# A change to a kernel

A Trainium2 kernel in raw Bass for eight cores. Each change is traced through the code before it is run; then its result is given, and at the end why.

## The inputs

From the reference program:

~~~python
kernel_name = 'mk_macaron_d2_jaxref_r4_1ac6cd'
~~~

The reference program's inputs, by name, type and shape, before any split over the cores:

~~~text
L0_attn_x: float32 [2, 2048, 256]
L0_attn_norm1_w: float32 [256]
L0_attn_norm2_w: float32 [256]
L0_attn_in_proj_w: float32 [1280, 256]
L0_attn_out_proj_w: float32 [256, 256]
L0_attn_fc_w: float32 [1024, 256]
L0_attn_proj_w: float32 [256, 1024]
L0_ffn_gamma: float32 [256]
L0_ffn_beta: float32 [256]
L0_ffn_w_q: float32 [2048, 256]
L0_ffn_keys: float32 [8, 64, 2, 128]
L0_ffn_key_in: float32 [4096, 256]
L0_ffn_key_out: float32 [4096, 256]
L1_attn_wq: float32 [16, 256, 16]
L1_attn_bq: float32 [16, 1, 16]
L1_attn_wk: float32 [16, 256, 16]
L1_attn_bk: float32 [16, 1, 16]
L1_attn_wv: float32 [16, 256, 16]
L1_attn_bv: float32 [16, 1, 16]
L1_attn_wo: float32 [256, 256]
L1_attn_bo: float32 [256]
L1_ffn_gate_W: float32 [256, 8]
L1_ffn_gate_b: float32 [8]
L1_ffn_expert_W: float32 [8, 256, 256]
L1_ffn_expert_b: float32 [8, 256]
~~~

## The kernel

This version passes the check below. Parts that the changes do not touch are left out, as marked.

~~~python
from contextlib import ExitStack
import numpy as np
import concourse.bass as bass
from concourse import mybir
F32 = mybir.dt.float32
F16 = mybir.dt.float16
BF16 = mybir.dt.bfloat16
U32 = mybir.dt.uint32
U16 = mybir.dt.uint16
ALU = mybir.AluOpType
ACT = mybir.ActivationFunctionType
AX_X = mybir.AxisListType.X
P = 128
D = 256
DH = D // P
LN_EPS = 1e-5
def wait_count(eng, sem, count):
    if count > 0:
        eng.wait_ge(sem, count)
# ... lines 20 to 34 left out
    def sb(self, name, shape, dt=F32):
        return self.stack.enter_context(self.nc.sbuf_tensor(f"{self.name}_{name}", shape, dt))
# ... lines 37 to 41 left out
def make_identities(nc, *idents):
    with Chip(nc, "ident") as c:
        zeroed = c.sem("zeroed")
        with nc.Block() as block:
            @block.gpsimd
            def _(pool):
# ... lines 48 to 50 left out
                for m in idents:
                    pool.affine_select(out=m[:], in_=m[:], compare_op=ALU.not_equal, fill=1.0,
                                       base=0, pattern=[[-1, P]], channel_multiplier=1)
def row_statistics(c, st, NT, mean, rstd, var_eps=None, x=None, x_in=None):
# ... lines 55 to 61 left out
    def statistics(dve):
# ... lines 63 to 68 left out
        dve.tensor_tensor(w[0][:], m0, m1, ALU.add)
        dve.tensor_tensor(w[1][:], m0, m1, ALU.subtract)
        dve.tensor_tensor(w[2][:], v0, v1, ALU.add)
# ... lines 72 to 74 left out
        dve.tensor_scalar(w[2][:], w[2][:], 1.0 / D, LN_EPS, ALU.mult, ALU.add)
        dve.drain()
        dve.scalar_tensor_tensor(out=w[1][:], in0=w[3][:], scalar=0.25, in1=w[2][:],
                                 op0=ALU.mult, op1=ALU.add).then_inc(var_ready, 1)
# ... lines 79 to 88 left out
def newton(dve, r, v, tmp):
# ... lines 90 to 93 left out
    dve.tensor_scalar(tmp, tmp, -0.5, 1.5, ALU.mult, ALU.add)
# ... lines 95 to 97 left out
def peer_ffn(nc, name, x, st, ident, ident16, NALL, NT, w, yT_dram, keys_dram, x_in=None):
    gamma, beta, w_q, keysT, key_inT, key_out = w
    H, K, NK, KD = 8, 8, 64, 128
    NE = NK * NK
    NJ = NE // P
    JG = 4
    NG = NJ // JG
    HK = H * K
    S = 2 * H * NK
    HM = P // 4
    MQ = P // 2 // NG
    WS = 4096.0
    KS = 64.0
# ... lines 111 to 114 left out
    with Chip(nc, name) as c:
        SPLIT_KEYS = x_in is not None
        keyin = c.sb("keyin", [P, 2, DH * NE], F16)
        keyout = c.sb("keyout", [P, 2, NJ * D], F16)
        wcp = c.sb("wcp", [P, 2, DH, S], F16)
        shift = c.sb("shift", [P, S], F16)
        shift_rows = c.sb("shift_rows", [P, P], F16)
        RT = LEAD + 1
        yTp = c.sb("yTp", [P, RT, 2, DH, P], F16)
# ... lines 124 to 128 left out
        PIECE = NJ * D // PIECES
        assert DH * NE == NJ * D
        def piece_of(buf, part, i):
            return buf[:, part, i * PIECE:(i + 1) * PIECE]
        KEYS = tuple((buf, which, part) for which, buf in enumerate((keyin, keyout)) for part in range(2))
        with Chip(nc, name + "a") as a:
            mean, rstd = a.sb("mean", [P, NALL]), a.sb("rstd", [P, NALL])
            wq = a.sb("wq", [P, 2 * H, D])
            kT = a.sb("kT", [P, 2 * H, NK])
            gb = a.sb("gb", [P, 2, DH])
            RY = 4
            y = a.sb("y", [P, RY, 2, D])
            yT = a.sb("yT", [P, RY, DH, 2, P])
            yTh = a.sb("yTh", [P, RY, 2, DH, 2, P], F16)
            wc = a.sb("wc", [P, DH, S])
            shift_wide, shift_high = a.sb("shift_wide", [P, S]), a.sb("shift_high", [P, S], F16)
# ... lines 145 to 184 left out
            with nc.Block() as block:
                @block.sync
                def _(sp):
# ... lines 188 to 201 left out
                    for buf, which, part in () if SPLIT_KEYS else KEYS:
                        sp.dma_start(buf[:, part, :], keys_dram[which, part]).then_inc(keys_there, 16)
                    for k in range(RY):
                        sp.wait_ge(stored[k], 16 * len(range(k, KEPT, RY)))
                def key_rest(dve, i):
                    dve.wait_ge(key_high, i + 1)
                    dve.scalar_tensor_tensor(out=piece_of(keyin, 1, i), in0=raw[:, i % RAW, :], scalar=KS,
                                             in1=piece_of(keyin, 0, i), op0=ALU.mult, op1=ALU.subtract
                                             ).then_inc(keys_low, 1)
                @block.gpsimd
                def _(pool):
# ... lines 213 to 215 left out
                    for i in range(PAIRS):
                        if i < KEPT:
                            pool.wait_ge(yT_ready, i + 1)
                            pool.tensor_tensor(yTh[:, i % RY, 1], yT[:, i % RY], yTh[:, i % RY, 0], ALU.subtract
                                               ).then_inc(y_low, 1)
                @block.vector
                def _(dve):
                    statistics(dve)
                    def y_pair(i, k):
                        wait_count(dve, transposed, i - RY + 1)
                        for a in range(2):
                            t = 2 * i + a
                            ins = dve.tensor_scalar(y[:, i % RY, a, :], tile_of(x, t), mean[:, one(t)], rstd[:, one(t)],
                                                    ALU.subtract, ALU.mult)
                        ins.then_inc(y_ready, 1)
                    def stats_pair(i, k):
                        dve.wait_ge(yT_ready, i + 1)
                        for h in range(DH):
                            st = bst[:, h, i, :]
                            ins = dve.bn_stats(st, yT[:, i % RY, h, :, :].rearrange("p a n -> p (a n)"))
                        ins.then_inc(stats_done, 1)
# ... lines 237 to 249 left out
                    dve.tensor_scalar(rv[:], mv[:, :, 1], 1e-5, None, ALU.add).then_inc(var_ready, 1)
# ... lines 251 to 259 left out
                    dve.tensor_tensor(xbias[:], gb[:, 1, :], rt[:], ALU.subtract)
                    dve.tensor_scalar(xscale[:], xscale[:], KS, None, ALU.mult)
                    dve.drain()
                    dve.tensor_copy(xbias_wide[:], xbias[:].unsqueeze(2).broadcast_to([P, DH, P])).then_inc(affine_ready, 1)
                    dve.wait_ge(fold_copied, 2 * DH)
                    for h in range(DH):
                        dve.wait_ge(scaled_high, h + 1)
                        dve.scalar_tensor_tensor(out=wcp[:, 1, h, :], in0=wc[:, h, :], scalar=xscale[:, h:h + 1],
                                                 in1=wcp[:, 0, h, :], op0=ALU.mult, op1=ALU.subtract)
                    dve.wait_ge(shift_copied, 2)
                    dve.tensor_tensor(shift[:], shift_wide[:], shift_high[:], ALU.subtract)
# ... lines 271 to 273 left out
                def _(pe):
# ... lines 275 to 282 left out
                    def fold(n):
# ... lines 284 to 288 left out
                        for r in range(H):
                            mm = pe.matmul(psW[:, n % 2, r * NK:(r + 1) * NK], wq[:, half * H + r, hd * P:(hd + 1) * P],
                                           kT[:, half * H + r, :], start=True, stop=True)
# ... lines 292 to 306 left out
                def _(act):
                    root(act)
                    def yT_pair(i, k):
# ... lines 310 to 313 left out
                        if i < KEPT:
                            act.activation(yTh[:, i % RY, 0].rearrange("p h a n -> p (h a n)"), psT[:, i % RY, :], ACT.Copy)
                        act.activation(yT[:, i % RY].rearrange("p h a n -> p (h a n)"), psT[:, i % RY, :], ACT.Copy
                                       ).then_inc(yT_ready, 1)
                        if SPLIT_KEYS:
                            act.wait_ge(keys_in[i % RAW], 16 * (i // RAW + 1))
                            act.activation(piece_of(keyin, 0, i), raw[:, i % RAW, :], ACT.Copy, scale=KS
# ... lines 321 to 323 left out
                    for n, pairs in enumerate(FOLDS):
                        pairs_of(act, FOLDS[n - 1] if n else 2, pairs, yT_pair)
                        act.wait_ge(folded, n + 1)
                        act.activation(wc[:, n // 2, (n % 2) * 512:(n % 2 + 1) * 512], psW[:, n % 2, :],
                                       ACT.Copy).then_inc(fold_copied, 1)
# ... lines 329 to 335 left out
                    for n in range(2):
                        act.wait_ge(shift_done, n + 1)
                        act.activation(shift_high[:, n * 512:(n + 1) * 512], psW[:, n, :], ACT.Copy, scale=KS)
                        act.activation(shift_wide[:, n * 512:(n + 1) * 512], psW[:, n, :], ACT.Copy, scale=KS
                                       ).then_inc(shift_copied, 1)
        with Chip(nc, name + "b") as b:
            sim = b.sb("sim", [P, S])
            top = b.sb("top", [P, 2 * H, K])
            topi = b.sb("topi", [P, 2 * H, K], U32)
            topf = b.sb("topf", [P, K, 2 * H], F16)
            pairs = b.sb("pairs", [P, H * K * K])
            pair = pairs[:].rearrange("p (h a b) -> p h a b", h=H, a=K)
            hot = pairs[:].bitcast(F16).rearrange("p (k n) -> p k n", k=K)
            best = b.sb("best", [P, K, H])
            pick = b.sb("pick", [P, K, H], U16)
            rank = b.sb("rank", [P, 2, HK], U16)
            ixy = b.sb("ixy", [P, 2, HK], F16)
            upper = b.sb("upper", [P, 2, HK], F16)
            expo = b.sb("expo", [P, K, H])
            ex = b.sb("ex", [P, K, H])
# ... lines 356 to 370 stand in the diff
            psO = b.ps("psO", [P, 2, 512])
            psA = b.ps("psA", [P, 2, 512])
            psS = b.ps("psS", [P, 512])
            psX = b.ps("psX", [P, 2, 512])
            psI = b.ps("psI", [P, 1024], F16)
            sims_done, sim_copied, sim_used = (
                b.sem(n) for n in ("sims_done", "sim_copied", "sim_used"))
            expo_ready, ex_ready, cat_ready, cat_turned, catT_ready = (
                b.sem(n) for n in ("expo_ready", "ex_ready", "cat_ready", "cat_turned", "catT_ready"))
            factors_ready, built, A_ready = b.sem("factors_ready"), b.sem("built"), b.sem("A_ready")
# ... lines 381 to 390 left out
                first = sum(n for at, n in SPLITS.items() if at < (t, g))
                return range(first, first + SPLITS.get((t, g), 0) if SPLIT_KEYS else first)
            def run(eng, step):
                for t in range(-LEAD, NT):
                    step(t, t // 2)
            def has(t):
                return 0 <= t < NT
            with nc.Block() as block:
# ... lines 399 to 405 stand in the diff
                            for i in splits(t, g):
                                pool.wait_ge(out_high, i + 1)
                                pool.tensor_tensor(piece_of(keyout, 1, i), G[:, i % RING, :], piece_of(keyout, 0, i),
                                                   ALU.subtract).then_inc(out_low, 1)
                    run(pool, step)
                @block.sync
                def _(sp):
                    def load_out_keys(i):
                        wait_count(sp, out_low, i - RING + 1)
                        src = key_out.rearrange("(c j) d -> c (j d)", j=NJ)
                        sp.dma_start(G[:, i % RING, :], src[:, i * PIECE:(i + 1) * PIECE]).then_inc(out_in[i % RING], 16)
                    def step(t, i, k=None):
# ... lines 418 to 425 left out
                        if SPLIT_KEYS and 0 <= t < len(KEYS):
                            buf, which, part = KEYS[t]
                            if buf is keyout:
                                sp.wait_ge(out_low, PIECES)
                            sp.dma_start(keys_dram[which, part], buf[:, part, :]).then_inc(keys_kept, 16)
# ... lines 431 to 434 left out
                def _(pe):
# ... lines 436 to 450 left out
                    def combine(t, g, k):
# ... lines 452 to 456 left out
                        for j in range(JG):
                            jj = g * JG + j
                            for n, (gp, kp) in enumerate(PASSES):
                                mm = pe.matmul(psX[:, k, 0:D], GP[:, g % RING, gp, j * P:(j + 1) * P],
                                               keyout[:, kp, jj * D:(jj + 1) * D],
                                               start=(jj == 0 and n == 0), stop=(jj == NJ - 1 and n == 2))
                        mm.then_inc(prod_used, 1)
                    def build(u, q):
                        h = q // (NG // 2)
# ... lines 466 to 475 stand in the diff
                        wait_count(pe, sim_copied, 2 * u + s)
                        cols = slice(s * 512, (s + 1) * 512)
                        for h in range(DH):
                            for n, (wp, yp) in enumerate(PASSES):
                                pe.matmul(psS[:], yTp[:, u % RT, yp, h, :], wcp[:, wp, h, cols],
                                          start=(h == 0 and n == 0), stop=False)
                        pe.matmul(psS[:], shift_rows[:], shift[:, cols], start=False, stop=True).then_inc(sims_done, 1)
                    def turn(u):
                        pe.wait_ge(cat_ready, u + 1)
                        wait_count(pe, catT_ready, u)
                        for n in range(NC):
                            mm = pe.transpose(psI[:, n * P:(n + 1) * P], cat[:, n, :, :].rearrange("p s n -> p (s n)"),
# ... lines 488 to 508 left out
                def _(act):
                    def split_high(t, g):
                        for i in splits(t, g):
                            act.wait_ge(out_in[i % RING], 16 * (i // RING + 1))
                            act.activation(piece_of(keyout, 0, i), G[:, i % RING, :], ACT.Copy, scale=KS)
                            act.activation(G[:, i % RING, :], G[:, i % RING, :], ACT.Copy, scale=KS).then_inc(out_high, 1)
                    def high(t, g):
                        act.wait_ge(prod_ready, NG * t + g + 1)
                        wait_count(act, prod_used, NG * t + g - RING + 1)
                        act.activation(GP[:, g % RING, 0, :], G[:, g % RING, :], ACT.Copy).then_inc(high_ready, 1)
                    def step(t, i, k=None):
                        k = t % 2 if k is None else k
                        u = t + LEAD
                        for g in range(NG):
# ... lines 523 to 529 left out
                                               ).then_inc(gelu_done, 1)
                            if g > 0 and has(t):
                                high(t, g - 1)
                            if g == 0 and has(t - 1):
                                high(t - 1, NG - 1)
                            if g == 2 and has(t + 2):
                                v = t + 2
                                act.wait_ge(cat_turned, v + 1)
# ... lines 538 to 544 stand in the diff
                                wait_count(act, prod_ready, NG * t)
                                dst = A[:, 1 - k, :, :].rearrange("p j (s m) -> p j s m", s=2)[:, :, :, g * MQ:(g + 1) * MQ]
                                src = psA[:, g % 2, :].rearrange("p (m s j) -> p j s m", s=2, j=NJ)
                                act.activation(dst, src, ACT.Copy, scale=PS / WS).then_inc(A_ready, 1)
                            if g == 6 and has(t + 3):
                                act.wait_ge(expo_ready, t + 4)
                                act.activation(ex[:], expo[:], ACT.Exp, scale=1 / KS).then_inc(ex_ready, 1)
                            if g in (4, 6) and has(u):
# ... lines 553 to 555 left out
                                act.activation(sim[:, half * 512:(half + 1) * 512], psS[:], ACT.Copy).then_inc(sim_copied, 1)
# ... lines 557 to 559 left out
                def _(dve):
# ... lines 561 to 563 left out
                        if g == 0:
                            dve.wait_ge(A_ready, NG * t + NG)
                        dve.tensor_tensor(G[:, g % RING, :], G[:, g % RING, :],
                                          A[:, k, g * JG:(g + 1) * JG, :].rearrange("p j n -> p (j n)"),
                                          ALU.mult).then_inc(prod_ready, 1)
                    def low(t, g):
                        dve.wait_ge(high_ready, NG * t + g + 1)
                        dve.tensor_tensor(GP[:, g % RING, 1, :], G[:, g % RING, :], GP[:, g % RING, 0, :], ALU.subtract
# ... lines 572 to 593 stand in the diff
                                if r % H == 0:
                                    dve.wait_ge(sim_copied, 2 * u + r // H + 1)
                                dve.max(top[:, r, :], sim[:, r * NK:(r + 1) * NK])
                        elif g == 1:
                            dve.drain()
                            for r in range(2 * H):
                                ins = dve.max_index(topi[:, r, :], top[:, r, :], sim[:, r * NK:(r + 1) * NK])
                            ins.then_inc(sim_used, 1)
                            dve.tensor_tensor(pair, top[:, 0:H, :].unsqueeze(3).broadcast_to([P, H, K, K]),
                                              top[:, H:2 * H, :].unsqueeze(2).broadcast_to([P, H, K, K]), ALU.add)
                        elif g == 2:
                            dve.drain()
                            dve.tensor_copy(topf[:].rearrange("p k r -> p r k"), topi[:])
                            for r in range(H):
                                dve.max(best[:, :, r], pair[:, r, :, :].rearrange("p a b -> p (a b)"))
                        elif g == 3:
                            dve.drain()
                            dve.tensor_tensor(expo[:], best[:], best[:, 0:1, :].broadcast_to([P, K, H]),
                                              ALU.subtract).then_inc(expo_ready, 1)
                            for r in range(H):
                                dve.max_index(pick[:, :, r], best[:, :, r], pair[:, r, :, :].rearrange("p a b -> p (a b)"))
                        elif g == 4:
# ... lines 616 to 619 left out
                            dve.tensor_tensor(hot, rank[:].rearrange("p a n -> p (a n)").unsqueeze(1).broadcast_to([P, K, 2 * HK]),
                                              iota8[:], ALU.is_equal)
                        elif g == 5:
                            hv = hot.rearrange("p k (a r h) -> p (k a) r h", a=2, h=H)
                            of = topf[:].rearrange("p k (a h) -> p (k a) h", a=2).unsqueeze(2).broadcast_to([P, 2 * K, K, H])
                            dve.tensor_tensor(hv, hv, of, ALU.mult)
                        elif g == 6:
                            for width in (K // 2, K // 4):
                                dve.drain()
                                dve.tensor_tensor(hot[:, 0:width], hot[:, 0:width], hot[:, width:2 * width], ALU.add)
                            dve.drain()
                            dve.tensor_tensor(ixy[:].rearrange("p a n -> p (a n)"), hot[:, 0], hot[:, 1], ALU.add)
                            dve.drain()
                            dve.tensor_scalar(upper[:, 0, :], ixy[:, 1, :], float(NJ), None, ALU.is_ge)
                            dve.tensor_scalar(upper[:, 1, :], ixy[:, 1, :], float(NJ), 1.0, ALU.is_ge, ALU.subtract)
                        else:
                            twice = lambda ap: ap.unsqueeze(1).broadcast_to([P, 2, HK])
                            dve.wait_ge(ex_ready, u + 1)
                            dve.tensor_reduce(total[:], ex[:].rearrange("p k h -> p h k"), AX_X, ALU.add)
                            dve.drain()
                            wait_count(dve, cat_turned, u)
# ... lines 641 to 658 stand in the diff
                        xt = tile_of(x, t)
                        dve.scalar_tensor_tensor(out=xt, in0=psX[:, k, 0:D], scalar=0.5 / (PS * KS), in1=xt,
                                                 op0=ALU.mult, op1=ALU.add).then_inc(x_added, 1)
                    def row_stats(t):
                        dve.bn_stats(st[:, t, :], x[:, t, :])
                    def step(t, i, k=None):
                        k = t % 2 if k is None else k
                        for g in range(NG):
# ... lines 667 to 694 left out
def moe_ffn(nc, name, x, st, ident, NT, w, tokens=None, x_stored=None):
    gate_w, gate_b, expert_w, expert_b = w
    E, KTOP = 8, 2
    SCORE_EPS, W_MIN = 1e-4, 0.1
    KS = 512.0
# ... lines 700 to 703 left out
    with Chip(nc, name) as c:
        mean, rstd = c.sb("mean", [P, NT]), c.sb("rstd", [P, NT])
        ew = c.sb("ew", [P, DH, E * D])
        ewp = c.sb("ewp", [P, 2, DH, E * D], F16)
# ... lines 708 to 711 left out
        iota = c.sb("iota", [P, E], U32)
        y = c.sb("y", [P, GT, D])
        yT = c.sb("yT", [P, 2, GT, DH, P])
        yTp = c.sb("yTp", [P, 2, 2, GT, DH, P], F16)
# ... lines 716 to 761 left out
        with nc.Block() as block:
            @block.gpsimd
            def _(pool):
                pool.iota(iota[:], [[1, E]], base=0, channel_multiplier=0).then_inc(consts, 1)
                def step(n, k):
                    for half in range(2 if has(n + 1) else 0):
                        pool.wait_ge(turn_copied, turns_before(n + 1) + half + 1)
                        tiles = slice(2 * half, 2 * half + 2)
                        pool.tensor_tensor(yTp[:, 1 - k, 1, tiles, :, :], yT[:, 1 - k, tiles, :, :],
                                           yTp[:, 1 - k, 0, tiles, :, :], ALU.subtract).then_inc(parts_ready, 1)
# ... lines 772 to 852 left out
            def _(act):
                root(act)
                def copy_tiles(n, half, k):
                    act.wait_ge(turned, turns_before(n) + half + 1)
                    tiles = slice(2 * half, 2 * half + 2)
                    act.activation(yT[:, k, tiles, :, :].rearrange("p a h n -> p (a h n)"), psT[:], ACT.Copy)
                    act.activation(yTp[:, k, 0, tiles, :, :].rearrange("p a h n -> p (a h n)"), psT[:], ACT.Copy
                                   ).then_inc(turn_copied, 1)
                def copy_comb(n):
                    act.wait_ge(turned, turns_of_comb(n) + 1)
                    wait_count(act, bias_done, 2 * n)
                    act.activation(combT[:].rearrange("e a n -> e (a n)"), psT[0:E, :], ACT.Copy
                                   ).then_inc(turn_copied, 1)
                def step(n, k):
# ... lines 867 to 869 left out
                    if n == -1:
                        act.wait_ge(w_in, 16 * (3 + DH))
                        for h in range(DH):
                            act.activation(ewp[:, 0, h, :], ew[:, h, :], ACT.Copy, scale=KS).then_inc(w_high, 1)
# ... lines 874 to 883 left out
            def _(dve):
                statistics(dve)
                def normalise(n):
                    wait_count(dve, turned, turns_before(n - 1) + 2 if n > 0 else 0)
                    for a in range(GT):
                        t = GT * n + a
                        ins = dve.tensor_scalar(y[:, a, :], tile_of(x, t), mean[:, one(t)], rstd[:, one(t)],
                                                ALU.subtract, ALU.mult)
                    ins.then_inc(y_ready, 1)
                def route_scores(n):
# ... lines 894 to 898 left out
                    dve.tensor_tensor(diff[:], score[:], big[:].unsqueeze(2).broadcast_to([P, GT, E]), ALU.subtract
                                      ).then_inc(diff_ready, 1)
                def route_weights(n, k, piece):
                    wide = lambda ap: ap.unsqueeze(2).broadcast_to([P, GT, E])
                    if piece == 0:
                        dve.wait_ge(ex_ready, n + 1)
                        dve.tensor_reduce(total[:], ex[:], AX_X, ALU.add)
# ... lines 906 to 917 left out
                    else:
                        dve.drain()
                        for q in range(KTOP):
                            dve.tensor_tensor(chosen[:, q, :, :], iota[:].unsqueeze(1).broadcast_to([P, GT, E]),
                                              besti[:, :, q:q + 1].broadcast_to([P, GT, E]), ALU.is_equal)
                        dve.tensor_reduce(total[:], two[:], AX_X, ALU.add)
# ... lines 924 to 926 left out
                        dve.tensor_tensor(chosen[:, 0, :, :], chosen[:, 0, :, :], chosen[:, 1, :, :], ALU.add)
# ... lines 928 to 931 left out
                def combine(n, u, k):
                    ep, tp = u % (E // 2), u // (E // 2)
                    for q in range(2):
# ... lines 935 to 938 left out
                        for a in range(2):
                            ta = 2 * tp + a
                            xt = tile_of(x, GT * n + ta)
                            ins = dve.scalar_tensor_tensor(out=xt, in0=psY[:, u % 2, a, q * D:(q + 1) * D],
                                                           scalar=comb[:, k, ta, e:e + 1], in1=xt,
                                                           op0=ALU.mult, op1=ALU.add)
                    ins.then_inc(duo_used, 1)
                def add_bias(n, half):
# ... lines 947 to 950 left out
                    dve.tensor_tensor(xt, psB[:], xt, ALU.add).then_inc(bias_added, 1)
                dve.wait_ge(consts, 1)
                def step(n, k):
                    if n == -1:
                        normalise(0)
                        for h in range(DH):
                            dve.wait_ge(w_high, h + 1)
                            dve.scalar_tensor_tensor(out=ewp[:, 1, h, :], in0=ew[:, h, :], scalar=KS, in1=ewp[:, 0, h, :],
                                                     op0=ALU.mult, op1=ALU.subtract).then_inc(w_split, 1)
# ... lines 960 to 986 left out
def recurrent_block(nc, name, x, st, ident, NT, SEQ, w):
    norm1, norm2, in_projT, out_projT, fcT, projT = w
    HD = 16
    CH = 64
    GT = 4
    SEG = GT * P
    NS = NT // GT
    NC = SEG // CH
# ... lines 995 to 997 left out
    KS = 512.0
    PASSES = ((0, 0), (0, 1), (1, 0))
    RES = float(1.0 / np.sqrt(2.0))
    QEPS = float(np.finfo(np.float32).eps)
    with Chip(nc, name) as c:
# ... lines 1003 to 1011 left out
        wip = c.sb("wip", [P, 2, DH, PARTS * D], F16)
        wfp = c.sb("wfp", [P, 2, DH, F], F16)
        wpp = c.sb("wpp", [P, 2, MF, D], F16)
# ... lines 1015 to 1023 left out
        h1p = c.sb("h1p", [P, 2, DH, SEG], F16)
# ... lines 1025 to 1029 left out
        chunk_end = c.sb("chunk_end", [P, DH, NC])
        prefix_end = c.sb("prefix_end", [P, DH, NC])
        state = c.sb("state", [P, DH, NC + 1])
        x1 = c.sb("x1", [P, GT, D])
        sq = c.sb("sq", [P, D])
        ms, root2, r2, r2t = (c.sb(n, [P, GT]) for n in ("ms", "root2", "r2", "r2t"))
        h2 = c.sb("h2", [P, GT, D])
        h2T = c.sb("h2T", [P, DH, SEG])
        h2p = c.sb("h2p", [P, 2, DH, SEG], F16)
        hidp = c.sb("hidp", [P, 2, MF, SEG], F16)
        PR = 3
# ... lines 1041 to 1080 left out
        with nc.Block() as block:
            @block.gpsimd
            def _(pool):
# ... lines 1084 to 1093 left out
                pool.affine_select(out=hv, in_=hv, compare_op=ALU.is_ge, fill=0.0, base=0,
                                   pattern=[[-HD, P // HD], [0, HD]], channel_multiplier=1).then_inc(consts, 1)
# ... lines 1096 to 1098 left out
                pool.affine_select(out=hv, in_=hv, compare_op=ALU.is_ge, fill=0.0, base=HD - 1,
                                   pattern=[[HD, P // HD], [0, HD]], channel_multiplier=-1).then_inc(consts, 1)
                def low_turned(src, parts, base, done):
                    for half in range(2):
                        cols = slice(2 * half * P, 2 * (half + 1) * P)
                        pool.wait_ge(turn_copied, base + half + 1)
                        pool.tensor_tensor(parts[:, 1, :, cols], src[:, :, cols], parts[:, 0, :, cols], ALU.subtract
                                           ).then_inc(done, 1)
                def step(n, k):
                    if runs(n + 2):
                        low_turned(h1T, h1p, turns_h1(n), h1_parts)
                    if runs(n - 1):
                        low_turned(h2T, h2p, turns_h2(n), h2_parts)
                        for m in range(MF):
                            pool.wait_ge(hid_high, MF * (n - 1) + m + 1)
                            pool.tensor_tensor(hidp[:, 1, m, :], hid[:, m, :], hidp[:, 0, m, :], ALU.subtract
# ... lines 1115 to 1120 left out
            def _(pe):
                pe.wait_ge(consts, 5)
                def turn(src, base, half):
                    wait_count(pe, turn_copied, base + half)
                    for hh in range(DH):
                        for b in range(2):
                            mm = pe.transpose(psT[:, (2 * hh + b) * P:(2 * hh + b + 1) * P],
                                              src[:, 2 * half + b, hh * P:(hh + 1) * P], ident[:])
# ... lines 1129 to 1201 left out
            def _(act):
# ... lines 1203 to 1206 left out
                def copy_turned(dst, parts, base, half):
                    cols = slice(2 * half * P, 2 * (half + 1) * P)
                    src = psT[:].rearrange("p (h n) -> p h n", h=DH)
                    act.wait_ge(turned, base + half + 1)
                    act.activation(dst[:, :, cols], src, ACT.Copy)
                    act.activation(parts[:, 0, :, cols], src, ACT.Copy).then_inc(turn_copied, 1)
                def mean_square(n):
                    act.wait_ge(x1_ready, n + 1)
                    for t in range(GT):
                        if t:
                            act.drain()
                        act.activation(sq[:], x1[:, t, :], ACT.Square, accum_out=ms[:, t:t + 1])
                    act.drain()
                    act.activation(root2[:], ms[:], ACT.Sqrt, bias=r_eps[:], scale=1.0 / D).then_inc(root2_ready, 1)
                def hid_parts_high(n, m):
                    act.wait_ge(emptied, fc_base(n) + m + 1)
                    act.activation(hidp[:, 0, m, :], hid[:, m, :], ACT.Copy).then_inc(hid_high, 1)
                def step(n, k):
                    if runs(n + 1):
                        wait_count(act, mixed_ready, n)
                        for m in range(TILES_P):
# ... lines 1228 to 1231 left out
                            src = psR[:, (proj_base(n) + m) % PR, :]
                            part = "qkvag"[m // DH]
                            if part in "qv":
                                ins = act.activation(dst, src, ACT.Copy, scale=1 / KS)
                            elif part == "k":
                                ins = act.activation(dst, src, ACT.Tanh, scale=1 / KS)
                            elif part == "a":
                                ins = act.activation(dst, src, ACT.Sigmoid, bias=two_bias[:], scale=1 / KS)
                            else:
                                ins = act.activation(dst, src, ACT.Sigmoid, scale=1 / KS)
                            ins.then_inc(emptied, 1)
# ... lines 1243 to 1266 left out
                    if n in (-2, -1):
                        for e, (w, parts) in enumerate(SPLIT):
                            if (e == 0) == (n == -2):
                                act.wait_ge(w_scaled, min(e + 1, 2))
                                act.activation(parts[:, 0, :, :], w, ACT.Copy, scale=KS).then_inc(w_high, 1)
                run(act, step)
            @block.vector
            def _(dve):
                statistics(dve)
                dve.tensor_scalar(t1[:], var_eps[:], -LN_EPS, None, ALU.add)
# ... lines 1277 to 1280 left out
                dve.tensor_scalar(t1[:], t3[:], 1e-6, None, ALU.add).then_inc(sq1_ready, 1)
# ... lines 1282 to 1287 left out
                def scale_weights(w, n, arrived, count):
                    dve.wait_ge(arrived, count)
# ... lines 1290 to 1296 left out
                def normalise(n):
                    wait_count(dve, turned, turns_h1(n - 3) + 2 if n > 0 else 0)
                    for b in range(GT):
                        t = GT * n + b
                        ins = dve.tensor_scalar(y[:, b, :], tile_of(x, t), mean[:, one(t)], scale1[:, one(t)],
                                                ALU.subtract, ALU.mult)
                    ins.then_inc(y_ready, 1)
                def second_norm(n):
                    dve.wait_ge(root2_ready, n + 1)
                    dve.reciprocal(r2[:], root2[:])
                    dve.tensor_scalar(r2t[:], ms[:], 1.0 / D, 1e-6, ALU.mult, ALU.add)
                    dve.drain()
                    newton(dve, r2[:], r2t[:], root2[:])
                    for b in range(GT):
                        ins = dve.tensor_scalar(h2[:, b, :], x1[:, b, :], r2[:, b:b + 1], None, ALU.mult)
                    ins.then_inc(h2_ready, 1)
# ... lines 1313 to 1318 left out
                def recurrence(n, parity):
                    five_of = FIVE[parity]
                    q, k, v, a, g = (five_of[:, part] for part in range(PARTS))
# ... lines 1322 to 1328 left out
                    dve.tensor_scalar(state[:, :, 0], state[:, :, NC], goes_on[:, one(n)], None, ALU.mult)
# ... lines 1330 to 1373 left out
                    dve.tensor_tensor(mixed[:], acc[:], v, ALU.add).then_inc(mixed_ready, 1)
                def finish(n):
# ... lines 1376 to 1378 left out
                    dve.scalar_tensor_tensor(out=xs, in0=psM[:].rearrange("p a n -> p (a n)"), scalar=RES / KS, in1=xs,
                                             op0=ALU.mult, op1=ALU.add).then_inc(mlp_added, 1)
                def first_residual(n):
# ... lines 1382 to 1388 left out
                    dve.scalar_tensor_tensor(out=x1f, in0=psX[:].rearrange("p a n -> p (a n)"), scalar=RES, in1=x1f,
                                             op0=ALU.mult, op1=ALU.add).then_inc(x1_ready, 1)
# ... lines 1391 to 1394 left out
                def split_rest(e):
                    w, parts = SPLIT[e]
                    dve.wait_ge(w_high, e + 1)
                    dve.scalar_tensor_tensor(out=parts[:, 1, :, :], in0=w, scalar=KS, in1=parts[:, 0, :, :],
                                             op0=ALU.mult, op1=ALU.subtract).then_inc(weights_ready, 1)
# ... lines 1400 to 1426 left out
def attention(nc, name, x, st, ident, identb, NB, NOWN, w, q_dram, k_dram, max_dram):
    wqk, bqk, wv, bv, woT, bo = w
    NH, HD = 16, 16
# ... lines 1430 to 1443 left out
    NG = NT // GT
# ... lines 1445 to 1447 left out
    with Chip(nc, name) as c:
        vaug = c.sb("vaug", [P, NH, NB, HD + 1])
        att = c.sb("att", [P, NH, ST, HD])
        with Chip(nc, name + "a") as a:
# ... lines 1452 to 1474 left out
            with nc.Block() as block:
# ... lines 1476 to 1492 left out
                def _(dve):
                    statistics(dve)
                    def normalise(g):
                        wait_count(dve, turned, 2 * (g - 1))
                        for q in range(GT):
                            t = g * GT + q
                            ins = dve.tensor_scalar(y[:, g % 2, q, :], x[:, t, :], mean[:, one(t)], rstd[:, one(t)],
                                                    ALU.subtract, ALU.mult)
                        ins.then_inc(y_ready, 1)
                    def values(g):
                        wide = lambda ap: ap.rearrange("p (n e) -> p n e", n=NH)
                        dve.wait_ge(v_done, g + 1)
                        for t in range(GT):
                            ins = dve.tensor_tensor(vaug[:, :, GT * g + t, 0:HD],
                                                    wide(psV[:, t // 2, (t % 2) * D:(t % 2 + 1) * D]),
                                                    wide(bv_sb[:]), ALU.add)
                        ins.then_inc(v_copied, 1)
# ... lines 1510 to 1583 left out
        with Chip(nc, name + "b") as u_:
# ... lines 1585 to 1596 left out
            SLOTS = 4
            psA = u_.ps("psA", [P, SLOTS, 512])
# ... lines 1599 to 1618 left out
            with nc.Block() as block:
# ... lines 1620 to 1651 left out
                def _(pe):
# ... lines 1653 to 1680 left out
                    def turn_max(v):
                        pe.wait_ge(m_ready, v + 1)
                        slot = free_slot(("max", v))
                        pe.transpose(psA[:, slot, 0:P // 2].bitcast(BF16), mcat[:], identb[:]).then_inc(m_turned, 1)
# ... lines 1685 to 1708 left out
                def _(act):
                    for n in steps:
                        for t in range(ST):
# ... lines 1712 to 1718 left out
                            if t == 1 and runs(n - 1):
                                act.wait_ge(pv_done, ST * n)
                                wait_count(act, o_turned, n - 1)
                                act.activation(oS[:], psO[:], ACT.Copy).then_inc(o_copied, 1)
                @block.vector
                def _(dve):
                    dve.wait_ge(consts, 1)
                    part_of = lambda j: mcat[:, j * ST:(j + 1) * ST]
                    def maxima(v):
# ... lines 1728 to 1738 left out
                        dve.tensor_tensor(part_of(2), mr[:], part_of(1), ALU.subtract).then_inc(m_ready, 1)
                    for n in steps:
                        for t in range(ST):
# ... lines 1742 to 1755 left out
                            if t == T_OUT and runs(n - 1):
# ... lines 1757 to 1759 left out
                                dve.tensor_reduce(osum[:], ov[:, :, 0:HD + 1, :], AX_X, ALU.add).then_inc(slot_read, 1)
# ... lines 1761 to 1765 left out
        with Chip(nc, name + "c") as o:
# ... lines 1767 to 1773 left out
            with nc.Block() as block:
# ... lines 1775 to 1779 left out
                def _(dve):
# ... lines 1781 to 1787 left out
                    for t in range(ST):
                        dve.wait_ge(projected, t + 1)
                        xt = x[:, NB + t, :]
                        dve.tensor_tensor(xt, psY[:, t % 2, 0:D], xt, ALU.add).then_inc(added, 1)
# ... lines 1792 to 1903 left out
    for core in range(CORES):
# ... lines 1905 to 1921 left out
~~~

## The check

Each version is built for the chip and then run in the instruction-level simulator with its race detector on. The run must end, and the outputs must be finite and agree with the reference within bounds. A version can fail by a data race, a semaphore race, a deadlock, NaN or inf, wrong values, a read of memory that it has not written, or a refusal by the build. The simulator fills memory that was never written with NaN and refuses most reads of bytes that still belong to an earlier tile.

## Change 1, to the kernel above

~~~diff
--- before.py
+++ after.py
@@ -356,15 +356,14 @@
             total = b.sb("total", [P, H])
             inv = b.sb("inv", [P, H])
             wt = b.sb("wt", [P, HK])
-            NC = 5
+            NC = 4
+            RUN = 4
             cat = b.sb("cat", [P, NC, 2, HK], F16)
-            catT = b.sb("catT", [P, 2, NC, P // 2], F16)
+            catT = b.sb("catT", [P, 2, NC, P // 2, RUN], F16)
             iota8 = b.sb("iota8", [P, K, 2 * HK], U16)
-            MI = 4
-            MB = HM // MI
-            iota64 = b.sb("iota64", [P, NK, MI], F16)
-            left = b.sb("left", [P, 2, MB, P, MI], F16)
-            right = b.sb("right", [P, 2, 2, MB, 2 * NJ, MI], F16)
+            iota128 = b.sb("iota128", [P, P], F16)
+            left = b.sb("left", [P, 2, HM, P], F16)
+            right = b.sb("right", [P, 2, 2, HM, 2 * NJ], F16)
             A = b.sb("A", [P, 2, NJ, P])
             G = b.sb("G", [P, RING, JG * P])
             GP = b.sb("GP", [P, RING, 2, JG * P], F16)
@@ -399,7 +398,7 @@
                 @block.gpsimd
                 def _(pool):
                     pool.iota(iota8[:], [[1, K], [0, 2 * HK]], base=0, channel_multiplier=0)
-                    pool.iota(iota64[:], [[1, NK], [0, MI]], base=0, channel_multiplier=0,
+                    pool.iota(iota128[:], [[1, P]], base=0, channel_multiplier=0,
                               allow_small_or_imprecise_dtypes=True).then_inc(consts, 1)
                     def step(t, i, k=None):
                         for g in range(NG):
@@ -466,10 +465,10 @@
                         pe.wait_ge(factors_ready, 2 * u + h + 1)
                         wait_count(pe, A_ready, NG * u + q - 1)
                         for n in range(MQ):
-                            mb, mi = divmod((q * MQ + n) % HM, MI)
+                            m = (q * MQ + n) % HM
                             for part in range(2):
-                                mm = pe.matmul(psA[:, q % 2, n * 2 * NJ:(n + 1) * 2 * NJ], left[:, h, mb, :, mi],
-                                               right[:, h, part, mb, :, mi], start=(part == 0), stop=(part == 1))
+                                mm = pe.matmul(psA[:, q % 2, n * 2 * NJ:(n + 1) * 2 * NJ], left[:, h, m, :],
+                                               right[:, h, part, m, :], start=(part == 0), stop=(part == 1))
                         mm.then_inc(built, 1)
                     def similarities(u, s):
                         pe.wait_ge(y_in[u % RT], 16 * (u // RT + 1))
@@ -538,7 +537,9 @@
                                 wait_count(act, factors_ready, 2 * v - 2)
                                 for s in range(2):
                                     src = psI[64 * s:64 * s + 64, 0:NC * P].rearrange("p (n s m) -> p n s m", n=NC, s=2)
-                                    ins = act.activation(catT[64 * s:64 * s + 64, k, :, :], src[:, :, s, :], ACT.Copy)
+                                    ins = act.activation(catT[64 * s:64 * s + 64, k, :, :, :],
+                                                         src[:, :, s, :].unsqueeze(3).broadcast_to([64, NC, P // 2, RUN]),
+                                                         ACT.Copy)
                                 ins.then_inc(catT_ready, 1)
                             if has(t + 1):
                                 act.wait_ge(built, NG * (t + 1) + g + 1)
@@ -572,22 +573,26 @@
                                           ).then_inc(parts_ready, 1)
                     def factors(u, h, stage, k):
                         ms = slice(h * HM, (h + 1) * HM)
-                        count = iota64[:].unsqueeze(1).broadcast_to([P, MB, NK, MI])
-                        def row(n):
-                            return catT[:, k, n, ms].rearrange("p (b i) -> p b i", i=MI).unsqueeze(2).broadcast_to([P, MB, NK, MI])
+                        def cells(ap):
+                            return ap.rearrange("p m (c r) -> p m c r", r=RUN)
+                        def count(width):
+                            return (iota128[:, 0:width].rearrange("p (c r) -> p c r", r=RUN).unsqueeze(1)
+                                    .broadcast_to([P, HM, width // RUN, RUN]))
+                        def row(n, width):
+                            return catT[:, k, n, ms, :].unsqueeze(2).broadcast_to([P, HM, width // RUN, RUN])
                         if stage == 0:
                             dve.wait_ge(catT_ready, u + 1)
                             wait_count(dve, built, NG * (u - 1) + (NG // 2) * (h + 1))
-                            dve.tensor_tensor(left[:, h, :, 0:NK, :], count, row(0), ALU.is_equal)
-                            dve.tensor_tensor(right[:, h, 0], count, row(2), ALU.is_equal)
+                            dve.tensor_tensor(cells(left[:, h]), count(P), row(0, P), ALU.is_equal)
                         elif stage == 1:
-                            dve.tensor_tensor(left[:, h, :, NK:P, :], count, row(1), ALU.is_equal)
+                            dve.tensor_tensor(cells(right[:, h, 0]), count(NK), row(1, NK), ALU.is_equal)
                         elif stage == 2:
                             dve.drain()
-                            dve.tensor_tensor(right[:, h, 1], right[:, h, 0], row(4), ALU.mult)
+                            dve.tensor_tensor(cells(right[:, h, 1]), cells(right[:, h, 0]), row(3, NK), ALU.mult)
                         else:
                             dve.drain()
-                            dve.tensor_tensor(right[:, h, 0], right[:, h, 0], row(3), ALU.mult).then_inc(factors_ready, 1)
+                            dve.tensor_tensor(cells(right[:, h, 0]), cells(right[:, h, 0]), row(2, NK), ALU.mult
+                                              ).then_inc(factors_ready, 1)
                     def picks(u, g):
                         if g == 0:
                             for r in range(2 * H):
@@ -641,18 +646,16 @@
                             dve.reciprocal(inv[:], total[:])
                             dve.scalar_tensor_tensor(out=cat[:, 0, :, :], in0=twice(ixy[:, 0, :]), scalar=2.0,
                                                      in1=twice(upper[:, 0, :]), op0=ALU.mult, op1=ALU.add)
-                            dve.scalar_tensor_tensor(out=cat[:, 2, :, :], in0=upper[:], scalar=-float(NJ),
+                            dve.scalar_tensor_tensor(out=cat[:, 1, :, :], in0=upper[:], scalar=-float(NJ),
                                                      in1=twice(ixy[:, 1, :]), op0=ALU.mult, op1=ALU.add)
-                            dve.drain()
                             weighted = lambda out: dve.scalar_tensor_tensor(
                                 out=out, in0=ex[:], scalar=WS, in1=inv[:].unsqueeze(1).broadcast_to([P, K, H]),
                                 op0=ALU.mult, op1=ALU.mult)
                             weighted(wt[:].rearrange("p (k h) -> p k h", h=H))
                             for n in range(2):
-                                weighted(cat[:, 3, n, :].rearrange("p (k h) -> p k h", h=H))
-                            dve.tensor_scalar(cat[:, 1, :, :], cat[:, 0, :, :], -float(NK), None, ALU.add)
+                                weighted(cat[:, 2, n, :].rearrange("p (k h) -> p k h", h=H))
                             dve.drain()
-                            dve.tensor_tensor(cat[:, 4, :, :], twice(wt[:]), cat[:, 3, :, :], ALU.subtract
+                            dve.tensor_tensor(cat[:, 3, :, :], twice(wt[:]), cat[:, 2, :, :], ALU.subtract
                                               ).then_inc(cat_ready, 1)
                     def add_x(t, k):
                         dve.wait_ge(prod_used, NG * t + NG)
~~~

### Trace

1. Hunks in order.
 - Declarations: `NC` 5→4, new `RUN = 4`; `cat` has 4 rows; `catT` becomes [P,2,4,64,4]; `iota64` becomes `iota128` [P,128]; `left` becomes [P,2,32,128]; `right` becomes [P,2,2,32,64].
 - Pool: the iota fills `iota128` and still increments `consts`.
 - PE `build`: operands indexed by `m` instead of `mb, mi`; `psA` and `built` unchanged.
 - ACT: the copy of `psI` into `catT` repeats each value four times; `catT_ready` unchanged.
 - DVE `factors`: new views; the left side is built in one op at stage 0, the right one-hot moves to stage 1, weights are rows 3 and 2.
 - DVE `picks`, last branch: rows renumbered, the `-NK` row removed, and one `dve.drain()` removed between the index rows and `weighted`.

2. Space. `left` was 2·8·128·4·2 = 16384 B and is 2·32·128·2 = 16384 B. `right` stays 16384 B. `catT` goes 1280→4096 B, `cat` 1280→1024 B, the iota 512→256 B. Net growth is 2304 B per partition. The whole total cannot be formed, because `RING`, `LEAD` and other buffers are left out; the growth is small.

3. Iota. `pattern=[[1, P]]` writes 0..127, all exact in fp16, on every partition. It is the last Pool instruction before the `consts` increment, so the increment belongs to the instruction that writes the new buffer. The DVE's wait on `consts` falls in left-out lines, and its count of increments is unchanged.

4. Left factor. Does one compare over 128 columns equal the two old ones? Row 0 is `2*ix + upper`, from 0 to 127. Formerly columns 64..127 compared 0..63 with that value minus 64. Now column c·4+r compares `iota128[4c+r]` with the same row. For value 70, old column 64+6 = 70 and new column 70 agree. Closed.

5. Right factor. Row 1 is now `-NJ*upper + iy`. For s = 0 it is iy mod 32; for s = 1, `upper` is ge−1 and the value is iy mod 32 + 32. `count(NK)` covers 0..63, so columns s·32+j match `2*NJ` = 64. Row 2 holds the high weight, row 3 the low. Stage 2 multiplies by `row(3, NK)` into part 1 and stage 3 by `row(2, NK)` into part 0: high in part 0, low in part 1. Numbering agrees everywhere printed.

6. Shapes. `row(n, width)`: `catT[:, k, n, ms, :]` is [P,32,4]; unsqueezed and broadcast it is [P,32,width/4,4], three free dims with steps 4, 0, 1. `count(P)` is [P,32,32,4] with steps 0, 4, 1. `cells(left[:, h])` is [P,32,32,4], and `cells(right[:, h, 0])` is [P,32,16,4] against width 64. Every tensor_tensor pattern has at most three free dims, the three 3-D patterns of that layout. Inputs and output start at partition 0 in SBUF, so no quadrant mismatch arises. Legal.

7. ACT copy. `src` is [64,4,2,64]; `src[:, :, s, :]` is [64,4,64], broadcast to [64,4,64,4]. Destination `catT[64*s:64*s+64, k]` is [64,4,64,4]. Three free dims on both sides, partition through dim 0, a PSUM read of fp16 at element alignment, and an SBUF write. All 4·64·4 cells of slot k are written on both partition halves before `catT_ready`. Columns 0..511 of `psI` are filled by `for n in range(NC)`. No unwritten byte is read.

8. Slot reuse of `catT`. Tile v waits `factors_ready` ≥ 2v−2, that is, both halves of tile v−2, the previous user of slot v%2. For v = 2 this is 2; for v = 5 it is 8. The last read of each half is stage 3, which carries the increment. Closed.

9. Reuse of `left` and `right`. Stage 0 waits `built` ≥ 8(u−1)+4(h+1). For u = 1, h = 0 that is 4: quarters 0..3 of tile 0, which used h = 0. The right write now sits in stage 1, later on the same queue, so it stays behind that wait. Stage 2 drains before reading `right[:, h, 0]`; stage 3 drains before overwriting it in place with identical patterns. `left` is written before both drains, so `factors_ready` covers it.

10. PE `build`. For q = 0, n = 0..7 gives m = 0..7; q = 3 gives 24..31; q = 4 wraps to 0 with h = 1. Weights are 128 contiguous columns, moving operand 64 columns. Output n·64 to (n+1)·64 reaches column 511 and stays in bank q%2. Each m is a start/stop pair on its own columns, as before. Closed.

11. The removed drain. The branch now runs: `dve.tensor_reduce(total[:], ...)`; `dve.drain()`; `wait_count(dve, cat_turned, u)`; `dve.reciprocal(inv[:], total[:])`; stt to `cat[:, 0]`; stt to `cat[:, 1]`; `weighted(wt...)`. Does anything after the removed line need something written before it? The old `cat[:, 1] = cat[:, 0] − NK` did, and it is gone. But `weighted` has `in1=inv[:].unsqueeze(1).broadcast_to(...)`, and `inv` is written by the reciprocal three instructions earlier.

12. Does another line order `reciprocal` before `weighted`? The only wait, on `cat_turned`, precedes the reciprocal. Neither stt carries an increment that the DVE waits on, and neither touches `inv`. The next `dve.drain()` follows all three `weighted` calls. So the read-after-write on `inv` has no drain and no semaphore. The Trainium skill's VectorE page says that the built-in pipeline flush does not make a same-engine read-after-write safe, and that a semaphore or one intervening DVE op removes the observed stale read. Two ops intervene here, so silicon would probably read right values. That is a timing observation, though, not an ordering edge.

13. How would a race detector take it? The printed code drains across gaps: `second_norm` runs reciprocal into `r2`, one other op, then `dve.drain()` before `newton` uses `r2`. Stage 2 of `factors` drains although stage 1 is a separate earlier call. One apparent counterexample is g == 5, which reads `hot` from g == 4 with no drain of its own. There `low` waits on `high_ready`, which follows a `prod_ready` increment of the DVE itself and may order the pair; the exact step order is left out. No such round trip lies between the reciprocal and `weighted`. The access therefore looks unordered on every tile, from the first execution at u = 0.

14. Remaining reads in that branch. `ixy` and `upper` come from g == 6 and are behind the branch's first drain. `ex` is behind `ex_ready`. `wt` and `cat[:, 2]` are behind the final drain before `cat[:, 3]` is formed and `cat_ready` incremented. `cat` reuse is behind `cat_turned` ≥ u. All close.

15. Weighing. Indexing, shapes, values, slots and the PE/ACT handshakes hold. The one fault is the lost ordering between `reciprocal` writing `inv` and `weighted` reading it, because the removed drain guarded two dependences and only one was removed. The expectation is a data-race report on `inv`. The remaining doubt is whether the detector counts intervening instructions as ordering.

Verdict before the run: it fails with a data race (chance of passing: 19 in 100).

### Result

The version failed with a data race.

~~~text
RaceCondition: Single-core race (core 0)
READ(peer0b_inv) without proper synchronization with prior op WRITE(peer0b_inv) which is DVE instruction #203, but this READ is only synchronized with DVE instructions through #202.
Prior Instruction I-18809 : DVE Reciprocal out=[dt.float32@peer0b_inv_set:[[8, 128], [1, 8]]] in=[dt.float32@peer0b_total_set:[[8, 128], [1, 8]]] 
Current Instruction I-18812 : DVE TensorScalarPtr out=[dt.float32@peer0b_wt_set:[[64, 128], [1, 64]]] in=[dt.float32@peer0b_ex_set:[[64, 128], [1, 64]], 4096, dt.float32@peer0b_inv_set:[[8, 128], [0, 8], [1, 8]]] op0=AluOpType.mult reverse0=False op1=AluOpType.mult reverse1=False apply_transpose=False is_tensor_scalar_addr=False is_scalar_tensor_tensor=True is_tensor_tensor_scan=False negate_second_output=False 
~~~

## Trying a fix

Steps 11 and 12 found this fault: the Reciprocal I-18809, DVE instruction #203, writes `inv`, and I-18812, the first `weighted` call into `wt`, reads it while synchronized only through #202. The repair supplies one drain after the reciprocal and before `weighted`, where the change removed it.

~~~diff
--- before.py
+++ after.py
@@ -649,4 +649,5 @@
                             dve.scalar_tensor_tensor(out=cat[:, 1, :, :], in0=upper[:], scalar=-float(NJ),
                                                      in1=twice(ixy[:, 1, :]), op0=ALU.mult, op1=ALU.add)
+                            dve.drain()
                             weighted = lambda out: dve.scalar_tensor_tensor(
                                 out=out, in0=ex[:], scalar=WS, in1=inv[:].unsqueeze(1).broadcast_to([P, K, H]),
~~~

The restored drain stands between the reciprocal and all three `weighted` calls, so every read of `inv` is ordered. It adds no count, no wait and no space. The two index rows before it and the final drain stay as they are. The remaining risk is a second fault that the first one hid, mainly in the left-out lines, in the new `catT` copy or in the space total; the trace closed the printed ones. Chance of passing: 88 in 100.

The patched version passed the check.

The run confirms that ordering `inv` before the `weighted` calls was all that the check still asked for; the patched version was not run on a chip. The patch cures the fault. It gives up only the removal of this `dve.drain()`: the two index ops must again finish before `weighted`, while the four-row `cat`, the repeated `catT` and the new layouts stay. The place is not the only possible one: by the rule, a drain anywhere after the reciprocal and before the first `weighted` call orders `inv`.

## Why change 1 failed

The rule is that a read on the Vector engine of what an earlier op on that engine wrote needs a drain or a semaphore between the two; ops in between are no ordering for the checker. It comes from the message, with support from the Trainium skill's VectorE page. Before the change, the `dve.drain()` after the two index rows gave that order to `inv` as well as to `cat[:, 0]`. On a chip the harm is unclear: that page measured stale reads between consecutive ops and says that one intervening op removed them, and here there are two.

The trace in hindsight. The forecast was right, and steps 11 and 12 decided it. The numbers recount: net growth of 2816 − 256 − 256 = 2304 B, the `factors_ready` waits of 2 and 8, and a `built` wait of 4 for u = 1, h = 0. One phrase of step 12 is false: `cat_turned` is not the branch's only wait, since `dve.wait_ge(ex_ready, u + 1)` stands there too, but it also comes before the reciprocal, so the conclusion holds. Step 9 leans on call order that left-out lines fix, and step 13 guessed about `hot` and said that the step order was left out. The result settles the doubt of step 15: the detector does not count intervening instructions as ordering. The patched version adds only the drain and passes, so the check found nothing against the layouts, slots and handshakes that the remaining steps closed.

To carry over. When a deleted instruction takes its neighbouring `dve.drain()` with it, list every read and write before that drain and every read and write after it on the engine, because the drain may also guard a pair, such as `inv`, that the deletion does not touch.
